# A change to a kernel

A Trainium2 kernel in Tile. Each change is traced through the code before it is run; then its result is given, and at the end why.

## The inputs

From the reference program:

~~~python
kernel_name = 'mk_cond_seq_d1_seqx_r2_a43de0'
~~~

The reference program's inputs, by name, type and shape:

~~~text
x: float32 [16, 512, 512]
cond_1024: float32 [16, 512]
mask_BxSxSx11_ik0: int32 [16, 512, 512, 11]
L0_cond_W_self: float32 [512, 1024]
L0_cond_b_self: float32 [512]
L0_cond_w_bias: float32 [11]
L0_cond_b_bias: float32 []
L0_cond_Wq: float32 [2, 512, 512]
L0_cond_bq: float32 [2, 512]
L0_cond_Wk: float32 [2, 512, 512]
L0_cond_bk: float32 [2, 512]
L0_cond_Wout: float32 [2, 16, 32, 512]
L0_cond_bout: float32 [2, 512]
~~~

## The kernel

This version passes the check below. Parts that the changes do not touch are left out, as marked.

~~~python
from contextlib import ExitStack
import concourse.bass as bass
import concourse.tile as tile
from concourse import mybir
from concourse._compat import with_exitstack
F32 = mybir.dt.float32
I32 = mybir.dt.int32
AF = mybir.ActivationFunctionType
ALU = mybir.AluOpType
AX = mybir.AxisListType
P = 128
NEG = -9000000000000000.0
# ... lines 13 to 33 left out
):
    nc = tc.nc
    B, F, N = xT.shape
    NG, L = adj.shape[3], adj.shape[4]
    H, DH = 16, 32
    C = F // P
    HL = P // DH
    NT = N // P
    BM = B * NG
    S = 2 * NG
    W = H * S
    ND = NG - 1
    WD = H * 2 * ND
    R = P // HL
    HN = (N - NG) // 2
    SCALE = float(1.0 / DH**0.5)
    PSUM = bass.MemoryType.PSUM
    DRAM = bass.MemoryType.DRAM
    const = ctx.enter_context(tc.tile_pool(name="const", bufs=1))
    dram = ctx.enter_context(tc.tile_pool(name="dram", bufs=1, space=DRAM))
    late = ctx.enter_context(tc.tile_pool(name="late", bufs=1))
    load = ctx.enter_context(tc.tile_pool(name="load", bufs=2))
    sfp = ctx.enter_context(tc.tile_pool(name="sfp", bufs=3))
# ... lines 57 to 64 stand in the diff
    qw = const.tile([P, C, B], F32, name="qw")
    qwD = const.tile([P, 2, B], F32, name="qwD")
    wb_sb = const.tile([P, L], F32, name="wb_sb")
    bb_sb = const.tile([P, 1], F32, name="bb_sb")
    kvn = const.tile([P, C, BM], F32, name="kvn")
    near = [const.tile([P, C, WD], F32, tag=f"g{i}", name=f"g{i}") for i in range(2)]
    own = const.tile([P, HL - 1, 2], F32, name="own")
    cq_d = dram.tile([B, H, 2, NG], F32, name="cq_d")
    EARLY = 5
    parts_of = ((0, EARLY), (EARLY, B))
    vw_d = [dram.tile([2, C, (hi - lo) * NG, P], F32, name=f"vw_d{lo}") for lo, hi in parts_of]
    bd_d = [dram.tile([C, hi - lo, 32, HL + 1, DH], F32, name=f"bd_d{lo}") for lo, hi in parts_of]
    g_d = dram.tile([C * C, P, B - 2, WD // C], F32, name="g_d")
    nz_d = dram.tile([B, N], F32, name="nz_d")
    xs, xns, rss, adjs, nzs, sfs, cqs, gs, vds, ves = [{} for _ in range(10)]
    adds, fulls, wts, outs, held, conds, prods = {}, {}, {}, [], [None] * 3, {}, {}
    sums, parts, done = {}, {}, {}
    ksums, fsums, terms, weighs, smalls, cqD, nzD, outsum, outt, whole = [{} for _ in range(10)]
    def behind(one, other):
        if other is not None:
            info = mybir.DependencyInfo(mybir.DependencyClass.Sync, mybir.DependencyReason.DATA)
            tc.add_manual_dep(one.ins, other.ins.name, info, reason="loads in turn")
    def load_x(b, ks=range(C), ins=None):
        if ks[0] == 0:
            if b % 4 == 3:
                t = late.tile([P, B, HL, 2, ND], F32, tag="st", name=f"x{b}").rearrange("p b h d m -> p (b h d m)")
                xs[b] = t[:, : C * N].rearrange("p (c n) -> p c n", c=C)
            else:
                xs[b] = load.tile([P, C, N], F32, tag=f"x{b % 4}", name=f"x{b}", bufs=1)
        at = slice(ks[0], ks[-1] + 1)
        behind(nc.sync.dma_start(xs[b][:, at], xT[b].rearrange("(c p) n -> p c n", p=P)[:, at]), ins)
    def load_xn(b, h, ins=None, js=slice(0, 2)):
        if js.start == 0:
            xns[b, h] = load.tile([P, 2, F], F32, tag="xn", name=f"xn{b}_{h}")
        rows = xn[b].rearrange("(p h j) f -> p h j f", h=2, j=2)[:, h]
        behind(nc.sync.dma_start(xns[b, h][:, js], rows[:, js]), ins)
    def load_adj(b, h, ins=None, ts=slice(0, 2)):
        if ts.start == 0:
            adjs[b, h] = load.tile([P, 2, S * L], I32, tag="adj", name=f"adj{b}_{h}", bufs=3)
        a = adj[b, h * 2 * P : (h + 1) * 2 * P].rearrange("(t p) d m l -> p t (d m l)", p=P)
        behind(nc.sync.dma_start(adjs[b, h][:, ts], a[:, ts]), ins)
    def load_cq(b, ins=None):
        cqs[b] = load.tile([P, 2, HL, S], F32, tag="cq", name=f"cq{b}")
        for p in range(2):
            behind(nc.sync.dma_start(
                cqs[b][bass.ts(p, P // 2)].rearrange("p c h m -> p (c h m)"),
                cq_d[b : b + 1, bass.ts(p, H // 2)].rearrange("b h d m -> b (h d m)").partition_broadcast(P // 2),
            ), ins if p == 0 else None)
    def load_keys(b, ks=range(C), ins=None):
        if ks[0] == 0:
            gs[b] = const.tile([P, C, WD], F32, tag=f"g{b % 2}", name=f"g{b}", bufs=1)
        src = g_d[:, :, b - 2]
        at = slice(C * ks[0], C * (ks[-1] + 1))
        to = gs[b].rearrange("p c (a w) -> p (c a) w", a=C)[:, at]
        behind(nc.sync.dma_start(to, src.rearrange("x p w -> p x w")[:, at]), ins)
    def load_values(b, ins=None, home=None):
        pool, tag = home or (gp, "vd")
        vds[b] = pool.tile([P, 2, HL + 1, DH], F32, tag=tag, name=f"vd{b}", bufs=1)
        for a in range(HL):
            of = bd_d[b >= EARLY][a // 2 * 2 : a // 2 * 2 + 2, b if b < EARLY else b - EARLY]
            behind(nc.sync.dma_start(
                vds[b][bass.ts(a, R)].rearrange("p c j g -> p c (j g)"), of.rearrange("c r j g -> r c (j g)")
# ... lines 127 to 137 left out
    def apart(b, home=None):
        pool, tag = home or (gp, "ve")
        ves[b] = pool.tile([P, 2, HL - 1, 2, DH], F32, tag=tag, name=f"ve{b}", bufs=1)
        for c in range(2):
            nc.gpsimd.tensor_mul(
                ves[b][:, c], vds[b][:, c, 1:HL].unsqueeze(2).to_broadcast([P, HL - 1, 2, DH]),
                own.unsqueeze(3).to_broadcast([P, HL - 1, 2, DH]),
            )
    def blocks(n):
# ... lines 147 to 149 left out
        for e in range(HL):
            for i in range(2):
                j = (e * S) // 32 + i
                for d in range(2):
                    lo = max(e * S + d * NG, 32 * j)
                    hi = min(e * S + (d + 1) * NG, 32 * j + 32)
                    if lo < hi:
                        m, r = lo - e * S - d * NG, lo - 32 * j
                        found.append((bb[:, r : r + hi - lo, j], vv[d, :, m : m + hi - lo, e]))
        return found
    def spill(n, queue=nc.sync):
        for _ in range(n):
            queue.dma_start(*copies.pop(0))
# ... lines 163 to 170 left out
    def store_nz(b):
        nc.sync.dma_start(nz_d[b].rearrange("(p j) -> p j", j=4), rss.pop((b, "flag")))
    def load_nz(b, ins=None):
        nzs[b] = load.tile([P, N], F32, tag="nz", name=f"nz{b}")
        behind(nc.sync.dma_start(nzs[b], nz_d[b : b + 1].partition_broadcast(P)), ins)
    def row_sums(b):
        t = rss[b] = load.tile([P, 2, F], F32, tag="xn", name=f"rx{b}")[:, 0]
        nc.gpsimd.tensor_add(t, xs[b][:, 0], xs[b][:, 1])
# ... lines 179 to 185 stand in the diff
        nc.vector.tensor_scalar(nzs[b], ps[:, :N], 0.0, None, ALU.not_equal)
    def weight_sums():
        (a11, a12), (a21, a22) = [[ws_v[:, 2 * j : 2 * j + 2, bass.ts(i, F // 2)] for j in range(2)] for i in range(2)]
        s1, s2, s3, s4 = (ws_s[:, i] for i in range(4))
        nc.gpsimd.tensor_add(s1, a21, a22)
# ... lines 191 to 193 left out
    def half(l):
        return slice(NG + l * HN, NG + (l + 1) * HN)
    def x_block(b, j, l):
        return xs[b][:, 2 * j : 2 * j + 2, half(l)]
    def x_sum(b, n):
        if b > 0:
            t = xsum.tile([P, 2, HN], F32, tag=f"t{n}", name=f"t{b}_{n}")
        else:
            if n == 1:
                held[0] = sfp.tile([P, C, N], F32, tag="sf", name="t0")
            t = held[0][:, n - 1, : 2 * HN].rearrange("p (k n) -> p k n", k=2)
        sums[b, n] = t
        one, two = {
# ... lines 207 to 211 left out
        done["xsum"] = nc.gpsimd.tensor_sub(t, one, two)
    def product(b, n):
# ... lines 214 to 218 left out
            5: (0, lambda: sums[b, 1]),
            6: (1, lambda: sums[b, 2]),
            7: (2, lambda: sums[b, 3]),
        }[n]
        x = x()
# ... lines 224 to 230 stand in the diff
                    at = i * P + a * P // 2
                    if isinstance(w, tuple):
                        lhs = ws_v[:, 2 * w[1] + k, bass.ds(w[0] * F // 2 + at, P // 2)]
                    else:
                        lhs = ws_s[:, w, k, bass.ds(at, P // 2)]
                    to = parts[b, home][bass.ts(a, P // 2)]
                    nc.tensor.matmul(
                        to[:, bass.ts(i, HN)], lhs, x[:, k], start=first and i + k == 0,
                        stop=last and i + k == 2, skip_group_check=True,
                    )
                    if last and i + k == 2:
                        nc.tensor.matmul(
                            to[:, 2 * HN :], lhs, x[:, k, : 512 - 2 * HN], start=False, stop=True, skip_group_check=True
                        )
    def partial(b, f, l):
        to = block(b, f, l)
        for i in range(2):
            done["partial"] = nc.vector.scalar_tensor_tensor(
                to[:, i], nzs[b][:, half(l)], qw[:, 2 * f + i, b : b + 1], parts[b, "a"][:, bass.ts(i, HN)],
                ALU.mult, ALU.add,
            )
    def block(b, f, l):
        return sfs[b][:, 2 * f : 2 * f + 2, half(l)]
    def joined(b, key, f, l):
        done["joined"] = nc.vector.tensor_add(
            block(b, f, l), parts[b, key][:, : 2 * HN].rearrange("p (i n) -> p i n", i=2), block(b, f, l)
# ... lines 257 to 260 left out
    def mask_mul(b, h, labels=range(11)):
        a = adjs[b, h].rearrange("p t (m l) -> p (t m) l", l=L)
        if labels[0] == 0:
            prods[b, h] = (msk if h == 0 or b == 0 else xsum).tile(
                [P, 2 * S, L + 1], F32, tag="prod", name=f"prod{b}_{h}", bufs=1
# ... lines 266 to 273 left out
    def mask_count(b, h):
        a = adjs[b, h]
        cond = msk.tile([P, 2 * S], F32, tag="cond", name=f"cond{b}_{h}")
        done["count"] = nc.vector.tensor_reduce(cond, a.rearrange("p t (m l) -> p (t m) l", l=L), AX.X, ALU.add)
        nc.gpsimd.tensor_scalar(prods[b, h][:, :, L], cond, 0.0, NEG, ALU.is_le, ALU.mult)
    def mask_sum(b, h):
        add = conds[b, h] = msk.tile([P, 2 * S], F32, tag="add", name=f"add{b}_{h}")
        done["masks"] = nc.vector.tensor_reduce(add, prods.pop((b, h)), AX.X, ALU.add)
        adds[b, h] = msk.tile([P, HL, S], F32, tag=f"both{h}", name=f"both{b}_{h}")
    def mask_spread(b, h, quarters=range(4)):
        add = conds[b, h]
        for a in quarters:
            p, u = bass.ts(a // 2, P // 2), a % 2
            done["spread"] = nc.scalar.copy(
                adds[b, h][p].rearrange("p (t u) m -> p t u m", u=2)[:, :, u],
                add[bass.ts(u, P // 2)].rearrange("p (t m) -> p t m", t=2),
            )
# ... lines 291 to 294 left out
    def key_sum(b, n, engine=nc.gpsimd):
# ... lines 296 to 298 left out
        elif n < 3:
            ksums[b, n] = xsum.tile([P, 2, 2, WD // HL], F32, tag=f"k{n}", name=f"k{b}_{n}")
        to, one, two = {
# ... lines 302 to 306 left out
        done["ksum"] = engine.tensor_sub(to, one, two)
    def feat_sum(b, n, engine=nc.gpsimd):
        if n < 4:
            fsums[b, n] = xsum.tile([P, 2, N // 2], F32, tag=f"f{n}", name=f"f{b}_{n}")
# ... lines 311 to 313 left out
        to, one, two = {
# ... lines 315 to 318 left out
        done["fsum"] = engine.tensor_sub(to, one, two)
    def pair(name, n):
        return ps_s.tile([P, HL, N // 2], F32, tag=f"s{n % 2}", name=name, bufs=1)
    def wide(t):
        return t[:, :, : HL * S]
    def score_terms(slot, of, keys, ks, first=0, groups=range(4)):
        for g in groups:
            for k in ks:
                for p in range(2):
                    nc.tensor.matmul(
                        slot(g)[bass.ts(p, P // 2), : HL * S].rearrange("p (h m) -> p h m", m=NG)[:, :, 1:],
                        of(k)[:, bass.ds(first + g * P // 2, P // 2)],
                        keys(k, p).rearrange("p (h m) -> p h m", m=ND),
                        start=False, stop=k == ks[-1], skip_group_check=True,
                    )
    def score_product(b, n):
        of, keys, to = {
# ... lines 336 to 343 left out
        score_terms(lambda g: terms[b, to][:, g], lambda k: of[:, k], lambda k, q: keys[:, k, q], range(2))
# ... lines 345 to 348 left out
    def split(t):
        return t.rearrange("p g (h m) -> p g h m", m=S)
# ... lines 351 to 353 left out
    def seed_d(b):
        terms[b, "d"] = pair(f"ps_d{b}", b + 1)
        nc.scalar.activation(split(wide(terms[b, "d"])), by_node(b, 0), AF.Copy)
    def seed_c(b):
        terms[b, "c"] = accs.tile([P, HL, N // 2], F32, tag="c", name=f"ps_c{b}")
        nc.scalar.activation(wide(terms[b, "c"]), cqD[b].unsqueeze(1).to_broadcast([P, HL, HL * S]), AF.Copy)
    def full_block(b, c, l):
        t = (msk, xsum)[c].tile([P, 2 * S, L + 1], F32, tag="prod", name=f"full{b}_{c}{l}", bufs=1)
        t = whole[c, l] = t.rearrange("p m l -> p (m l)")[:, : HL * HL * S].rearrange("p (g w) -> p g w", g=HL)
        nc.gpsimd.tensor_add(split(t), cqs[b][:, c].unsqueeze(1).to_broadcast([P, HL, HL, S]), by_node(b, l))
    def seed_block(b, c, l, tiles):
        terms[c, l] = tiles
        n = HL // len(tiles)
        for i, t in enumerate(tiles):
# ... lines 368 to 374 left out
    def weigh_plain(b, c, l, i=0):
# ... lines 376 to 380 left out
        mx = soft.tile([P, n, per // HL], F32, tag="mx", name=f"mx{b}_{c}{l}{i}")
        nc.vector.tensor_reduce(mx, f, AX.X, ALU.max)
        at = weighs[b, c, l][:, bass.ts(i, n)]
# ... lines 384 to 387 left out
    def total_part(b, c, l, i):
        f = weighs[b, c, l][:, bass.ts(i, 2)].rearrange("p g (h m) -> p (g h) m", m=NG)
        sm = soft.tile([P, per // 2], F32, tag="sm", name=f"sm{b}_{c}{l}{i}")
        smalls[i] = terms[c, l][i][:, 0, bass.ds(HL * S, per // 2)] if i else sm
        nc.vector.tensor_reduce(sm, f, AX.X, ALU.add)
        nc.vector.reciprocal(smalls[i], sm)
    def normal_part(b, c, l, i, engine):
        f = weighs[b, c, l][:, bass.ts(i, 2)].rearrange("p g (h m) -> p (g h) m", m=NG)
        engine.tensor_mul(f, f, smalls.pop(i).unsqueeze(2).to_broadcast([P, per // 2, NG]))
# ... lines 397 to 400 left out
    def key_bias(b):
        cqD[b] = msk.tile([P, HL * S], F32, tag="cqD", name=f"cqD{b}", bufs=1)
        c0, c1 = (cqs[b][:, c].rearrange("p h m -> p (h m)") for c in range(2))
        nc.gpsimd.tensor_sub(cqD[b], c1, c0)
    def new_block(b, c, l):
        t = weighs[b, c, l] = soft.tile([P, HL, HL * S], F32, tag="w", name=f"w{b}_{c}{l}", bufs=4)
        return t
    def taken(b, c, l, ins=None):
        behind(nc.scalar.activation(new_block(b, c, l), wide(terms[b, "a"]), AF.Copy), ins)
    def masked(b, c, l):
        t = split(weighs[b, c, l])
        done["masked"] = nc.gpsimd.tensor_add(t, t, by_node(b, l))
    def lowered(b, c, l):
        done["lowered"] = nc.vector.tensor_add(
            split(new_block(b, c, l)), split(wide(terms[b, "a"])), by_node(b, l)
        )
    def joined_with(b, key, c, l):
        t = weighs[b, c, l]
        done["mixed"] = nc.vector.tensor_add(t, wide(terms[b, key]), t)
    def heads(t):
        return t.rearrange("p g (h m) -> p (g h) m", m=NG)
    per = HL * H // 2
    def weigh(b, c, l, engine=None):
        f = heads(weighs[b, c, l])
        if engine is None:
            mx = terms[b + (c < l), "d"][:, 2 * c + l, bass.ds(HL * S, per)]
        else:
            mx = soft.tile([P, per], F32, tag="mx", name=f"mx{b}_{c}{l}")
# ... lines 429 to 433 left out
    def total(b, c, l):
        sm = smalls[b, c, l] = soft.tile([P, per], F32, tag="sm", name=f"sm{b}_{c}{l}")
        nc.vector.tensor_reduce(sm, heads(weighs[b, c, l]), AX.X, ALU.add)
        done["sum"] = nc.vector.reciprocal(sm, sm)
    def normal(b, c, l):
        f = heads(weighs[b, c, l])
        done["normal"] = nc.gpsimd.tensor_mul(
            f, f, smalls.pop((b, c, l)).unsqueeze(2).to_broadcast([P, per, NG])
        )
    def turn(b, c, l):
        if b not in wts:
            wts[b] = work.tile([P, 2, 2, W], F32, tag="wt", name=f"wt{b}")
        done["turn"] = nc.vector.transpose(wts[b][:, c, l], weighs.pop((b, c, l)).rearrange("p g w -> p (g w)"))
    def new_outs(b, homes=None):
        homes = homes or ((accs, "f0"), (accs, "f1"), (accs, "c"))
        tiles = [
            pool.tile([P, 1 + (tag[0] != "f"), 512], F32, tag=tag, name=f"ps_o{b}_{tag}", bufs=1) for pool, tag in homes
# ... lines 451 to 457 left out
    def attend(b, spans=((0, 0, 2 * HL), (1, 0, 2 * HL)), banks=range(HL)):
        ve = ves[b].rearrange("p c j i g -> p c (j i g)")
        pairs, ones = ((1, 2, 1), (5, 2, 3)), ((0, 1, 0), (3, 1, 2), (4, 1, 2), (7, 1, 4))
        runs = (ones, spans[:1]), (pairs, spans), (ones, spans[1:])
        for c, lo, hi, at, n, j in [(*span, *of) for group, those in runs for span in those for of in group]:
            for a in banks:
                r = bass.ts(a, R)
                nc.tensor.matmul(
                    outsum[b][a][bass.ds(at // 2 * DH, n * DH), bass.ds(c * N // 2 + lo * R, (hi - lo) * R)].rearrange(
                        "p (n r) -> p n r", r=R
                    ),
                    ve[r, c, bass.ds((at - 1) * DH, n * DH)] if 0 < j < HL else vds[b][r, c, j],
                    wts[b][r, c].rearrange("p l (g w) -> p (l g) w", g=HL)[:, lo:hi, bass.ts(j, 32)],
                    start=False, stop=n == 1 + (c == 0), skip_group_check=True,
# ... lines 472 to 474 left out
    def finish(b, a):
        if b not in outt:
            outt[b] = work.tile([P, C, N], F32, tag="o", name=f"o{b}", bufs=1)
# ... lines 478 to 481 left out
    def relieve(b, a):
        if b not in outt:
            outt[b] = work.tile([P, C, N], F32, tag="o", name=f"o{b}", bufs=1)
        to = spread_out(outt[b], a)
        nc.scalar.activation(to, outsum[b][a].rearrange("p (c n r) -> p c n r", c=2, r=R), AF.Relu)
    def residual(b, a):
        to = spread_out(outt[b], a)
        nc.gpsimd.tensor_add(to, to, spread_out(xs[b], a))
    def end(b, p, c, engine, us=slice(0, 2)):
        to, of = (
            t[:, 2 * p + c].rearrange("p (n u r) -> p u n r", u=2, r=R)[:, us] for t in (outt[b], xs[b])
        )
        ps = ends[b][p][:, us, bass.ts(c, N // 2)].rearrange("p u (n r) -> p u n r", r=R)
        if engine is nc.vector:
            for u in range(us.stop - us.start):
                nc.vector.scalar_tensor_tensor(to[:, u], ps[:, u], 0.0, of[:, u], ALU.max, ALU.add)
        elif engine is nc.scalar:
            nc.scalar.activation(to, ps, AF.Relu)
        else:
            engine.tensor_add(to, to, of)
    def add_rows(b, p, c, engine):
        to = outt[b][:, 2 * p + c]
        engine.tensor_add(to, to, xs[b][:, 2 * p + c])
    def store(b, cs, ins=None):
        for c in cs:
            behind(nc.sync.dma_start(out[b, bass.ts(c, P)], outt[b][:, c]), ins)
    def feed_a(b):
        t, _ = parts[b] = [accs.tile([P, 512], F32, tag=f"f{i}", name=f"ps_f{b}_{i}") for i in range(2)]
        for i in range(2):
            nc.scalar.activation(t[:, bass.ts(i, HN)], nzs[b][:, half(0)], AF.Copy, scale=qw[:, 2 + i, b : b + 1])
    def feed_d(b):
        for i in range(2):
            nc.scalar.activation(
                parts[b][1][:, bass.ts(i, HN)], nzs[b][:, half(0)], AF.Copy, scale=qwD[:, i, b : b + 1]
            )
    def flag_difference(b):
        nzD[b] = xsum.tile([P, HN], F32, tag="nzD", name=f"nzD{b}")
        nc.gpsimd.tensor_sub(nzD[b], nzs[b][:, half(1)], nzs[b][:, half(0)])
    def feed_c(b):
        for i in range(2):
            nc.scalar.activation(parts[b][1][:, bass.ts(i, HN)], nzD[b], AF.Copy, scale=qw[:, 2 + i, b : b + 1])
    def feed(b, j):
        return parts[b][j][:, : 2 * HN].rearrange("p (i n) -> p i n", i=2)
    def self_product(b, n):
# ... lines 526 to 535 left out
        for i in range(2):
            for k in range(2):
                for a in range(2):
                    at = i * P + a * P // 2
                    if isinstance(w, tuple):
                        lhs = ws_v[:, 2 * w[1] + k, bass.ds(w[0] * F // 2 + at, P // 2)]
                    else:
                        lhs = ws_s[:, w, k, bass.ds(at, P // 2)]
                    nc.tensor.matmul(
                        parts[b][n in (2, 3, 5)][bass.ts(a, P // 2), bass.ts(i, HN)], lhs, x[:, k],
                        start=False, stop=k == 1, skip_group_check=True,
                    )
    def self_sum(b, n):
        if n < 4:
            sums[b, n] = xsum.tile([P, 2, HN], F32, tag=f"t{n}", name=f"t{b}_{n}")
        to, one, two = {
# ... lines 552 to 556 left out
        done["xsum"] = nc.gpsimd.tensor_sub(to, one, two)
    def self_copy(b, f, l):
        done["copied"] = nc.scalar.activation(block(b, f, l), feed(b, 0), AF.Copy)
    def self_join(b, f, l):
        done["joined"] = nc.vector.tensor_add(block(b, f, l), feed(b, 1), block(b, f, l))
    def self_lift(b):
        for i in range(2):
            done["lift"] = nc.vector.scalar_tensor_tensor(
# ... lines 565 to 571 stand in the diff
        kvT = sp.tile([P, C, BM], F32, name="kvT")
        q_sb = sp.tile([P, C, B], F32, name="q_sb")
        sel = sp.tile([P, B], F32, name="sel")
        bs_sb = sp.tile([P, C], F32, name="bs_sb")
        bk_sb = sp.tile([P, 2, C], F32, name="bk_sb")
        bq_sb = sp.tile([P, 2, C], F32, name="bq_sb")
        bqw = sp.tile([P, 2, C], F32, name="bqw")
        bqbd = sp.tile([P, 2, C, DH], F32, name="bqbd")
        ones = sp.tile([P, P], F32, name="ones")
        br_sb = sp.tile([P, F], F32, name="br_sb")
        ws_q = load.tile([P, C, F], F32, tag="x2", name="ws_q", bufs=1)
        wk_sb = [sfp.tile([P, C, F], F32, tag="sf", name=f"wk{d}") for d in range(2)]
        kvD = sfp.tile([P, C, N], F32, tag="sf", name="kvD")[:, :, : B * ND]
        with tc.tile_pool(name="setup_k", bufs=1) as sk:
# ... lines 586 to 589 left out
            ps_q = ps_s.tile([P, 2, 512], F32, tag="s0", name="ps_q4", bufs=1)
            for a in range(HL):
                nc.vector.memset(ps_q[:, 0, bass.ts(a, F // HL)], 0.0)
            for c in range(C):
                nc.vector.memset(bqbd[:, :, c], 0.0)
            nc.gpsimd.memset(sel, 0.0)
            for k in range(C):
                nc.gpsimd.affine_select(
# ... lines 598 to 604 stand in the diff
                queue.dma_start(sb, src.rearrange("(c p) f -> p c f", p=P))
            def kv_rows(k):
                rows(xkv[:, k : k + 1], xkvT[bass.ts(k, P)])
            def weight_rows(k, queue):
                rows(ws_v[:, k : k + 1], wsT[bass.ts(k, P)], queue)
            for k in range(C - 1):
# ... lines 611 to 622 left out
            for d in range(2):
                rows(wq_sb[:, d], wq[d])
            nc.sync.dma_start(br_sb, b_row.partition_broadcast(P))
            load_x(0)
            nc.sync.dma_start(wb_sb, w_bias.partition_broadcast(P))
            load_adj(0, 0)
            nc.sync.dma_start(bq_sb, bq)
            nc.sync.dma_start(bb_sb, b_bias.partition_broadcast(P))
# ... lines 631 to 642 stand in the diff
                        kv_ps[fc][bass.ts(a, w), :BM], ws_v[:, k, bass.ds(fc * P + a * w, w)], xkv[:, k],
                        start=(k == 0), stop=(k == C - 1),
                    )
            for k in range(C - 1):
                for fc in range(C - (k == C - 2)):
                    kv_terms(fc, k, 2 * R)
            for k in range(C):
                nc.tensor.matmul(
                    ps_q[bass.ds(k * DH, B), 0], q_sb[:, k], ws_q[:, k], start=True, stop=True
                )
            ps_n = ps_s.tile([P, 2, 512], F32, tag="s1", name="ps_nk", bufs=1)[:, 0]
# ... lines 654 to 659 left out
            for c in range(C):
                for a in range(HL):
                    nc.tensor.matmul(
                        ps_q[bass.ts(a, R), 1, bass.ts(c, B)], q4[:, bass.ds(c * P + a * R, R)], sel, start=True, stop=True
                    )
            ps_w = ps_q[:, 1, : C * B].rearrange("p (c b) -> p c b", b=B)
            nc.scalar.copy(qw, ps_w)
            for fc, k in ((1, 3), (2, 3), (3, 2), (3, 3)):
                kv_terms(fc, k)
            for fc in range(C):
                qp = sk.tile([P, B, NG], F32, tag="qp", name=f"qp{fc}", bufs=4)
                engine = nc.gpsimd if fc else nc.vector
                engine.tensor_mul(
                    qp, nzk.rearrange("p (b m) -> p b m", m=NG),
                    (qw if fc else ps_w)[:, fc].unsqueeze(2).to_broadcast([P, B, NG]),
                )
                nc.vector.tensor_add(
                    kvn[:, fc], kv_ps[fc][:, :BM], qp.rearrange("p b m -> p (b m)")
# ... lines 678 to 684 stand in the diff
            nc.vector.tensor_sub(qwD, qw[:, :2], qw[:, 2:])
            weight_sums()
            row_sums(0)
# ... lines 688 to 694 stand in the diff
                        nc.tensor.matmul(
                            ps[bass.ts(a, R), : B * ND], wk_sb[d][:, k, bass.ds(jc * P + a * R, R)], kvD[:, k],
                            start=(k == 0), stop=(k == C - 1),
                        )
                if len(ks) == C:
                    key_end(d, jc)
            def key_end(d, jc):
                by = bk_sb[:, d, jc : jc + 1]
                nc.vector.tensor_scalar(khD[:, d * C + jc], of[d, jc][:, : B * ND], by, by, ALU.add, ALU.subtract)
            early = ps_s.tile([P, 2, 512], F32, tag="s0", name="ps_k", bufs=1)
            of = {(d, 0): early[:, d] for d in range(2)}
            def bias_terms(d, c):
                t = msk.tile([P, H * S], F32, tag="full", name=f"bqt{d}{c}")[:, :F]
                nc.vector.scalar_tensor_tensor(
                    t, wq_sb[:, d, c], 1.0, br_sb, ALU.mult, ALU.mult, accum_out=bqw[:, d, c : c + 1],
                )
            def biases():
                nc.vector.tensor_add(bqw, bqw, bq_sb)
                for hl in range(HL):
                    nc.scalar.activation(
                        bqbd[bass.ts(hl, DH), :, :, hl], bqw[bass.ts(hl, DH)], AF.Copy, scale=SCALE
# ... lines 716 to 722 stand in the diff
                        start=True, stop=True,
                    )
# ... lines 725 to 731 stand in the diff
                    nc.gpsimd.dma_start(
                        cq_d[:, bass.ts(c, HL), d].rearrange("b h m -> h b m"),
                        t[c * DH : c * DH + HL].rearrange("p (b m) -> p b m", m=NG),
                    )
            ended = []
# ... lines 737 to 743 stand in the diff
                        nc.tensor.matmul(
                            ps[bass.ds(i * rows + a * R, R)], kvT[:, k, bass.ds(t * P + a * R, R)], wo_sb[d][:, k],
                            start=(k == 0), stop=(k == C - 1),
                        )
                if k == C - 1:
                    ended.append((t, ds, ps))
            def value_pieces():
                while ended:
                    t, ds, ps = ended.pop()
                    rows = min(P, BM - t * P)
                    if (t, ds) == (1, (1,)):
                        v = load.tile([P, 2, S * L], F32, tag="adj", name="v11", bufs=3).rearrange("p t w -> p (t w)")[:, :F]
                    else:
                        v = msk.tile([P, H * S], F32, tag="full", name=f"v{t}{ds[0]}")[:, :F]
                    nc.vector.scalar_tensor_tensor(v, br_sb, 0.5, ps, ALU.mult, ALU.add)
                    for i, d in enumerate(ds):
                        edge = EARLY * NG
                        for n, lo, hi in ((0, 0, edge), (1, edge, rows)) if t == 0 else ((1, 0, rows),):
                            nc.gpsimd.dma_start(
                                vw_d[n][d, :, bass.ds(t * P + lo - n * edge, hi - lo)].rearrange("c r w -> r c w"),
                                v[bass.ds(i * rows + lo, hi - lo)].rearrange("p (c w) -> p c w", c=C),
# ... lines 765 to 804 stand in the diff
                            )
                        nc.sync.dma_start(g_d[C * fc + hg], st[:, 2:].rearrange("p b h d m -> p b (h d m)"))
            def block_product(n):
                product(0, n)
                f, args = {
# ... lines 810 to 813 left out
                f(*args)
            steps = {
                "b": [(biases, ())],
                "c": [(bias_scores, (d,)) for d in range(2)],
                "m": [(bias_terms, (d, c)) for c in range(C) for d in range(2)],
                "n": [(row_flags, (b,)) for b in range(2)],
                "p": [(block_product, (n,)) for n in (1, 2, 6, 7, 5, 4, 3)],
# ... lines 821 to 840 stand in the diff
                        key_rows(*rest[r], (k,))
                if C - 1 in ks:
# ... lines 843 to 905 stand in the diff
                    load_cq(1)
    accs = ctx.enter_context(tc.tile_pool(name="ps_loop", bufs=1, space=PSUM))
    soft = ctx.enter_context(tc.tile_pool(name="soft", bufs=2))
    gp = ctx.enter_context(tc.tile_pool(name="gp", bufs=1))
    xsum = ctx.enter_context(tc.tile_pool(name="xsum", bufs=1))
    work = ctx.enter_context(tc.tile_pool(name="work", bufs=2))
    with tc.manual_schedule():
# ... lines 913 to 916 left out
        for b in range(B - 1):
            one, two, more, further = b > 0, b > 1, b + 1 < B, b + 2 < B
            def at(yes, f, *args):
                if yes:
                    f(*args)
            score_product(b, 1)
            key_sum(b, 2)
            at(one, weigh, b - 1, 0, 1)
# ... lines 925 to 927 left out
            elif more:
# ... lines 929 to 940 left out
            if more:
# ... lines 942 to 944 left out
            if more:
                feed_d(b + 1)
                self_sum(b + 1, 2)
            at(one, key_bias, b)
            at(more, flag_difference, b + 1)
            score_product(b, 2)
            at(one, expo, b - 1, 0, 1)
            for q in range(2, 4):
                at(two, finish, b - 2, q)
            at(two, store, b - 2, range(1, 2), done.get(("out", 3)))
            at(b == 1, load_xn, 3, 1)
            at(two, turn, b - 1, 1, 0)
            at(two, store, b - 2, range(2, 3), done.get("turn"))
# ... lines 958 to 960 left out
            if more:
                at(one, mask_mul, b + 1, 0, range(0, 4))
# ... lines 963 to 967 left out
            if more:
                at(one, load_keys, b + 1, range(1, 2), done["weigh"])
# ... lines 970 to 973 left out
                at(one, mask_mul, b + 1, 0, range(4, 7))
            at(b == 1, self_join, b + 1, 0, 0)
            if one:
# ... lines 977 to 981 left out
            if more:
# ... lines 983 to 986 left out
                mask_mul(b + 1, 0, range(7 if one else 0, 11))
            if b != 1:
                total(b, 0, 0)
                at(one and more, load_keys, b + 1, range(2, 3), done["sum"])
# ... lines 991 to 999 left out
            at(one and more, load_keys, b + 1, range(3, 4), done["sum" if b == 1 else "lowered"])
            at(two, turn, b - 1, 0, 1)
            at(two and more, load_cq, b + 1, done.get("turn"))
            at(two, apart, b - 1)
            if more:
                self_product(b + 1, 6)
                self_lift(b + 1)
                at(further, load_x, b + 2, range(1), done["lift"])
                mask_count(b + 1, 0)
            if b == 1:
                turn(0, 0, 1)
                load_cq(2, done["turn"])
            at(further, load_x, b + 2, range(1, 2), done["count"])
            turn(b, 0, 0)
            at(further, load_x, b + 2, range(2, 3), done["turn"])
# ... lines 1015 to 1021 left out
            if more:
                mask_sum(b + 1, 0)
                at(further, load_x, b + 2, range(3, 4), done["masks"])
# ... lines 1025 to 1031 left out
            at(0 < b < B - 3, load_xn, b + 3, 0, done["mixed"], slice(0, 1))
            at(0 < b and further, store_nz, b + 2)
            weigh(b, 1, 1)
            at(0 < b < B - 3, load_xn, b + 3, 0, done["weigh"], slice(1, 2))
            if more:
# ... lines 1037 to 1044 left out
            at(more, mask_mul, b + 1, 1, range(6, 11))
# ... lines 1046 to 1049 left out
            if more:
                at(b == 1, apart, 0)
                at(b != 1 and further, key_sum, b + 1, 1)
                mask_spread(b + 1, 0)
                mask_count(b + 1, 1)
                at(0 < b < B - 3, load_xn, b + 3, 1, done["count"], slice(0, 1))
                self_join(b + 1, 1, 1)
                at(0 < b < B - 3, load_xn, b + 3, 1, done["joined"], slice(1, 2))
# ... lines 1058 to 1066 left out
            at(further, load_adj, b + 2, 0, done["mixed"], slice(0, 1 + (b == 0)))
            weigh(b, 1, 0)
            at(one, new_outs, b - 1)
            at(one, seed_out, b - 1, 2)
            at(one, seed_out, b - 1, 3)
            expo(b, 1, 0)
            def rounds(b):
                turn(b, 1, 1)
                at(further, load_adj, b + 2, 0, done["turn"], slice(1, 2))
# ... lines 1076 to 1142 left out
        load_values(b, home=(xsum, "k1"))
# ... lines 1144 to 1209 left out
def kernel(**inputs):
# ... lines 1211 to 1217 left out
    B, N, F = x.shape
    NG = 20
# ... lines 1220 to 1240 left out
    arrays, args = {}, []
    for name, a in host.items():
        a = np.ascontiguousarray(a)
        arrays[f"in_{name}"] = a
        args.append(nc.dram_tensor(f"in_{name}", a.shape, mybir.dt.from_np(a.dtype), kind="ExternalInput").ap())
    args.append(nc.dram_tensor("out_T", (B, F, N), F32, kind="ExternalOutput").ap())
# ... lines 1247 to 1250 left out
~~~

## The check

Each version is built for the chip and then run in the instruction-level simulator with its race detector on. The run must end, and the outputs must be finite and agree with the reference within bounds. A version can fail by a data race, a semaphore race, a deadlock, NaN or inf, wrong values, a read of memory that it has not written, or a refusal by the build. The simulator fills memory that was never written with NaN and refuses most reads of bytes that still belong to an earlier tile. Tile gives a tile its slot at its first write; tiles of one tag take their slots in the order in which the code first writes them, while other ready work may be reordered; a deadlock over slots is found when the kernel is built.

## Change 1, to the kernel above

~~~diff
--- before.py
+++ after.py
@@ -57,8 +57,8 @@
     msk = ctx.enter_context(tc.tile_pool(name="msk", bufs=2))
     ps_s = ctx.enter_context(tc.tile_pool(name="ps_s", bufs=2, space=PSUM))
     acc = {}
-    def bank(name):
-        return acc["pool"].tile([P, 512], F32, tag="acc", name=name)
+    def bank(name, i):
+        return acc["pool"].tile([P, 512], F32, tag=f"acc{i}", name=name)
     ctx.enter_context(tc.manual_schedule())
     ws_v = const.tile([P, C, F], F32, name="ws_v")
     ws_s = const.tile([P, 4, 2, F // 2], F32, name="ws_s")
@@ -179,7 +179,7 @@
         for k in range(2, C):
             nc.gpsimd.tensor_add(t, t, xs[b][:, k])
     def row_flags(b):
-        ps = bank(f"ps_nz{b}")
+        ps = bank(f"ps_nz{b}", 1)
         for a in range(HL):
             nc.tensor.matmul(ps[bass.ts(a, R), :N], ones[:, :R], rss[b], start=True, stop=True)
         nzs[b] = load.tile([P, N], F32, tag="nz", name=f"nz{b}")
@@ -224,7 +224,7 @@
         home = "d" if n == 2 else "c" if n in (3, 5) else "a"
         first, last = n in (1, 2, 5), n in (2, 3, 4)
         if first:
-            parts[b, home] = bank(f"ps_{home}{b}")
+            parts[b, home] = bank(f"ps_{home}{b}", int(home == "a"))
         for i in range(2):
             for k in range(2):
                 for a in range(2):
@@ -565,7 +565,7 @@
                 block(b, 0, 1)[:, i], nzs[b][:, half(1)], qwD[:, i, b : b + 1],
                 parts[b][0][:, bass.ts(i, HN)], ALU.mult, ALU.add,
             )
-    with tc.tile_pool(name="setup", bufs=1) as sp, tc.tile_pool(name="ps_acc", bufs=4, space=PSUM) as acc["pool"]:
+    with tc.tile_pool(name="setup", bufs=1) as sp, tc.tile_pool(name="ps_acc", bufs=1, space=PSUM) as acc["pool"]:
         wq_sb = sp.tile([P, 2, C, F], F32, name="wq_sb")
         wo_sb = [sp.tile([P, C, F], F32, name="wo0")]
         khD = sp.tile([P, 2 * C, B * ND], F32, name="khD")
@@ -598,7 +598,8 @@
                     out=sel, in_=sel, pattern=[[-1, B]], compare_op=ALU.not_equal, fill=1.0,
                     base=-k * DH, channel_multiplier=1,
                 )
-            warm = bank("ps_warm")
+            extra = acc["pool"].tile([P, 2, 512], F32, tag="t2", name="ps_kv")
+            warm = extra[:, 1]
             for _ in range(6):
                 nc.tensor.matmul(warm[:, :P], ones, ones, start=True, stop=True)
             def rows(sb, src, queue=nc.sync):
@@ -631,12 +632,10 @@
             wo_sb.append(load.tile([P, C, F], F32, tag="x2", name="wo1", bufs=1))
             for d in range(2):
                 rows(wo_sb[d], woT[d])
-            load_x(1)
-            load_adj(0, 1)
             nc.gpsimd.tensor_add(rsk, xkv[:, 0], xkv[:, 1])
             for k in range(2, C):
                 nc.gpsimd.tensor_add(rsk, rsk, xkv[:, k])
-            kv_ps = [bank(f"ps_kv{fc}") for fc in range(C)]
+            kv_ps = [*(bank(f"ps_kv{fc}", fc) for fc in range(2)), extra[:, 0], extra[:, 1]]
             def kv_terms(fc, k, w=R):
                 for a in range(P // w):
                     nc.tensor.matmul(
@@ -678,7 +677,7 @@
                 )
                 each = kvn[:, fc].rearrange("p (b m) -> p b m", m=NG)
                 nc.vector.tensor_sub(
-                    kvD[:, fc].rearrange("p (b m) -> p b m", m=ND), each[:, :, 1:],
+                    kvD[:, fc].rearrange("p (m b) -> p b m", b=B), each[:, :, 1:],
                     each[:, :, :1].to_broadcast([P, B, ND]),
                 )
                 nc.scalar.activation(kvT[:, fc], kvn[:, fc], AF.Identity, bias=bs_sb[:, fc : fc + 1])
@@ -688,7 +687,7 @@
             own_rows()
             def key_rows(d, jc, ks=range(C)):
                 if ks[0] == 0 and (d, jc) not in of:
-                    of[d, jc] = bank(f"ps_k{d}{jc}")
+                    of[d, jc] = bank(f"ps_k{d}{jc}", d)
                 ps = of[d, jc]
                 for k in ks:
                     for a in range(HL):
@@ -716,7 +715,7 @@
                     )
         with tc.tile_pool(name="setup_g", bufs=3) as sg:
             def bias_scores(d):
-                ps = bank(f"ps_c{d}")
+                ps = bank(f"ps_c{d}", 1)
                 for c in range(C):
                     nc.tensor.matmul(
                         ps[bass.ts(c, DH), : B * ND], bqbd[:, d, c], khD[:, d * C + c],
@@ -725,7 +724,7 @@
                 t = stages["c"][:, d, :BM]
                 nc.scalar.copy(
                     t.rearrange("p (b m) -> p b m", m=NG)[:, :, 1:],
-                    ps[:, : B * ND].rearrange("p (b m) -> p b m", m=ND),
+                    ps[:, : B * ND].rearrange("p (m b) -> p b m", b=B),
                 )
                 nc.gpsimd.tensor_add(t, t, bb_sb.to_broadcast([P, BM]))
                 for c in range(C):
@@ -737,7 +736,7 @@
             def values(t, ds, k):
                 rows = min(P, BM - t * P)
                 if k == 0:
-                    held[1 + t // 2] = bank(f"ps_v{t}{ds[0]}")
+                    held[1 + t // 2] = bank(f"ps_v{t}{ds[0]}", int((t, ds) == (0, (1,))))
                 ps = held[1 + t // 2]
                 for i, d in enumerate(ds):
                     for a in range(rows // R):
@@ -765,40 +764,38 @@
                             )
             stages = {"c": load.tile([P, 2, F], F32, tag="xn", name="c")}
             nc.gpsimd.memset(stages["c"][:, :, :BM], 0.0)
-            def keys(runs):
-                pairs = [ps_s.tile([P, 2, 512], F32, tag=f"s{i}", name=f"ps_g{runs[0]}{i}", bufs=1) for i in range(2)]
-                at = 0
-                for fc, hg, d, lo, hi in runs:
-                    n = (hi - lo) * ND
-                    for hl in range(HL):
-                        r = bass.ts(hl, DH)
-                        nc.tensor.matmul(
-                            pairs[hl // 2][:, hl % 2, at : at + n], wq_sb[r, d, hg, bass.ts(fc, P)],
-                            khD[r, d * C + hg, lo * ND : hi * ND], start=at == 0, stop=True, skip_group_check=True,
-                        )
-                    at += n
-                if not units and runs is bursts[-1]:
-                    for hl in range(HL):
-                        r = bass.ts(hl, DH)
-                        nc.tensor.matmul(
-                            pairs[hl // 2][:, hl % 2, at:], wq_sb[r, 0, 0, :P], khD[r, 0, : 512 - at],
-                            start=False, stop=True, skip_group_check=True,
-                        )
-                at = 0
-                for fc, hg, d, lo, hi in runs:
-                    n = (hi - lo) * ND
+            def keys(n):
+                runs = bursts[n]
+                pairs = [ps_s.tile([P, 2, 512], F32, tag=f"s{i}", name=f"ps_g{n}{i}", bufs=1) for i in range(2)]
+                both = acc["pool"].tile([P, 2, 512], F32, tag="t2", name=f"ps_g{n}2") if n + 1 < len(bursts) else None
+                each = [sorted(runs, key=lambda run: hl % 2 == (run[5] > 0)) for hl in range(HL)]
+                gone = [0] * HL
+                while any(each):
+                    hl = min((hl for hl in range(HL) if each[hl]), key=lambda hl: gone[hl])
+                    fc, hg, d, lo, hi, more, at = each[hl].pop(0)
+                    r, w = bass.ts(hl, DH), (hi - lo) * B
+                    gone[hl] += w
+                    to = both[:, hl // 2, bass.ds(hl % 2 * 256 + at, w)] if more else pairs[hl // 2][:, hl % 2, bass.ds(at, w)]
+                    one = nc.tensor.matmul(
+                        to, wq_sb[r, d, hg, bass.ts(fc, P)], khD[r, d * C + hg, lo * B : hi * B],
+                        start=at == 0 and not (more and hl % 2), stop=True, skip_group_check=True,
+                    )
+                    if more:
+                        behind(one, done.get(("key", hl - 1)) if hl % 2 and at == 0 else None)
+                        done["key", hl] = one
+                for fc, hg, d, lo, hi, more, at in runs:
                     if (fc, hg) not in stages:
                         stages[fc, hg] = (late if hg == C - 1 else sg).tile([P, B, HL, 2, ND], F32, tag="st", name=f"st{fc}{hg}")
                     st = stages[fc, hg]
                     for half in range(2):
-                        to = st[:, lo:hi, bass.ts(half, 2), d].rearrange("p b h m -> p h b m")
-                        of = pairs[half][:, :, at : at + n].rearrange("p h (b m) -> p h b m", m=ND)
+                        to = st[:, :, bass.ts(half, 2), d, lo:hi].rearrange("p b h m -> p h m b")
+                        of = both[:, half].rearrange("p (h w) -> p h w", h=2) if more else pairs[half]
+                        of = of[:, :, bass.ds(at, (hi - lo) * B)].rearrange("p h (m b) -> p h m b", b=B)
                         if half == 0:
                             nc.scalar.activation(to, of, AF.Copy, scale=SCALE)
                         else:
                             nc.vector.tensor_scalar(to, of, SCALE, None, ALU.mult)
-                    at += n
-                    if d == 1 and hi == B:
+                    if d == 1 and hi == ND:
                         for b in range(2):
                             nc.gpsimd.tensor_copy(
                                 near[b][:, fc, bass.ts(hg, WD // C)], st[:, b].rearrange("p h d m -> p (h d m)")
@@ -821,20 +818,18 @@
                 "v": [(values, (t, (d,), k)) for t in range(2) for d in range(2) for k in range(C)],
                 "w": [(values, (2, (0, 1), k)) for k in range(C)],
             }
-            plan = "mmvv bvv vvc vvc vvn vvw vw vw wn p p p p p p p".split()
-            units = [(fc, hg, d, b) for fc in range(C) for hg in range(C) for d in range(2) for b in range(B)]
+            plan = "mm mmm mmmvvv vvv vvvb cvvv vvc vvn wwwn wp pp pp pp".split()
+            units = [(fc, hg, d, m) for fc in range(C) for hg in range(C) for d in range(2) for m in range(ND)]
             bursts = []
-            while units:
-                runs = []
-                for fc, hg, d, b in units[: 25 + (len(bursts) % 5 < 3)]:
-                    if runs and runs[-1][:3] == (fc, hg, d):
-                        runs[-1] = (*runs[-1][:4], b + 1)
+            for lo in range(0, len(units), 48):
+                bursts.append([])
+                for i, (fc, hg, d, m) in enumerate(units[lo : lo + 48]):
+                    more, at = i // 32, i % 32 * B
+                    if at and bursts[-1][-1][:3] == (fc, hg, d):
+                        bursts[-1][-1][4] = m + 1
                     else:
-                        runs.append((fc, hg, d, b, b + 1))
-                del units[: 25 + (len(bursts) % 5 < 3)]
-                bursts.append(runs)
+                        bursts[-1].append([fc, hg, d, m, m + 1, more, at])
             rest = [(d, hg) for hg in range(C) for d in range(2)]
-            first = None
             for rs, ks in (((0, 2), (0, 1)), ((1, 3), (0, 1)), ((0, 1), (2, 3)), ((2, 3), (2, 3))):
                 for k in ks:
                     for r in rs:
@@ -843,63 +838,57 @@
                     for r in rs:
                         key_end(*rest[r])
             del rest[:4]
-            for n, runs in enumerate(bursts):
-                for i in range(len(rest)):
-                    if (i < 1 and n > 0) or any(fc == 0 and (d, hg) == rest[0] for fc, hg, d, _, _ in runs):
-                        key_rows(*rest.pop(0))
-                if n in (3, 4):
-                    values(*steps["v"].pop(0)[1])
+            for n in range(len(bursts)):
                 if n == 0:
                     bo_rows = [load.tile([P, N], F32, tag="nz", name=f"bo{d}") for d in range(2)]
                     for d in range(2):
                         nc.sync.dma_start(bo_rows[d], bout[d : d + 1].partition_broadcast(P))
-                keys(runs)
-                if n == 8:
+                keys(n)
+                if n == 1:
+                    load_x(1)
+                if n == 2:
+                    load_adj(0, 1)
+                if n == 5:
                     mask_count(0, 0)
-                if n == 14:
+                if n == 9:
                     mask_count(0, 1)
-                if n == 17:
+                if n == 11:
                     mask_sum(0, 1)
-                value_pieces()
-                if rest:
-                    for kind in "mm" if n else ():
-                        f, args = steps[kind].pop(0)
-                        f(*args)
-                    continue
-                if n == 7:
+                if n < 2:
+                    for _ in range(2):
+                        key_rows(*rest.pop(0))
+                if n == 4:
                     mask_mul(0, 0)
-                first = n if first is None else first
-                for kind in plan[n - first] if n - first < len(plan) else ():
+                for kind in plan[n]:
                     f, args = steps[kind].pop(0)
                     f(*args)
                     if kind == "w":
                         value_pieces()
-                if n == first:
+                value_pieces()
+                if n == 2:
                     for d in range(2):
                         nc.gpsimd.tensor_add(br_sb, br_sb, bo_rows[d])
-                if n > first:
-                    value_pieces()
-                if n == 10:
-                    mask_sum(0, 0)
-                    load_cq(0)
-                if n == 9:
+                if n == 5:
                     row_sums(1)
                     copies = blocks(0)
-                if n > 13:
+                if n == 6:
+                    mask_sum(0, 0)
+                if 5 < n < 12:
                     spill(1, nc.gpsimd)
                     spill(1)
-                if n == 11:
+                if n == 7:
+                    load_cq(0)
                     mask_mul(0, 1)
                     new_self(0)
                     for i in range(1, 5):
                         x_sum(0, i)
-                if 10 < n < 15:
-                    mask_spread(0, 0, (n - 11,))
-                if n == 16:
+                if 6 < n < 9:
+                    mask_spread(0, 0, (2 * n - 14, 2 * n - 13))
+                if n == 10:
                     gs.update(enumerate(near))
                     key_sum(0, 1)
                     load_adj(1, 0)
-                if n == 18:
+                if n == 11:
                     mask_spread(0, 1)
                     key_bias(0)
                     load_adj(1, 1)
~~~

### Trace

**1. Hunks in order.**
- `bank(name, i)`: tag `acc{i}` in place of one rotating `acc`.
- `row_flags`: acc1. `product`: home "a" on acc1, "c" and "d" on acc0.
- `ps_acc` gets bufs=1.
- `extra` has tag `t2`, two banks, and holds warm and kv 2 and 3. kv 0 and 1 are on acc0 and acc1.
- `load_x(1)` and `load_adj(0, 1)` move into the bursts.
- `kvD`, and so `khD`, is laid out (m b). `bias_scores` reads that layout.
- `key_rows`: acc{d}. `bias_scores`: acc1. `values`: acc0, except (0,(1,)) on acc1.
- `keys(n)`: 48 units a burst, a third pair `both`, a manual dependence, filler matmuls removed.
- - New burst list, new `plan`, `if n ==` steps renumbered.

**2. Sizes.** NG=20, ND=19, C=4, HL=4, R=32. The 256-column split and `values(2, (0, 1), k)` with 64 rows fit B=16, BM=320, so B is taken as 16; N=512 from `adj`. PSUM: s0 and s1 take 4 banks, acc0 and acc1 one each, t2 two, total 8. It fits.

**3. Bursts.** Units: 4·4·2·19 = 608. 608/48 gives 12 full bursts and one of 32, so 13. `plan` has 13 words. Letters: m 2+3+3=8; v 3+3+3+3+2+2=16; b 1; c 2; n 2; w 3+1=4; p 1+2+2+2=7. Each equals its list. The last burst has `more`=0 throughout, matching `n + 1 < len(bursts)`. Whether the prefix comparison merges neighbours or leaves one-unit runs, columns and values are the same.

**4. Layout.** `kvD[:, fc]` viewed as p b m with b innermost takes `each[:, :, 1:]`, [P,16,19] on both sides. `khD` columns lo·16 to hi·16 are therefore m-major. The evacuation splits (m b), giving p h m b, against `st[:, :, 2 heads, d, lo:hi]` as p h m b. Shapes agree. Head hl sits at `both[:, hl//2, hl%2*256+at]`; the reader takes `both[:, half]`, h=hl%2. Consistent. `d == 1 and hi == ND` fires once per (fc, hg).

**5. Are keys ready?** Burst 0 covers hg0 and ten units of hg1 d0: done beforehand. Burst 1 (units 48 to 95) reaches hg2 d1; (0,2) and (1,2) are made after `keys(0)`. Burst 2 reaches hg3; (0,3) and (1,3) follow `keys(1)`. Ready.

**6. Row tiles in one bank.** Heads 0 and 1 use row tiles 0 and 32 and now share bank `both[:, 0]`. The Trainium skill's PSUM page says two TensorE writes from different row tiles into one bank collide. Do they overlap? Even heads sort `more` first: 256 columns, then 512. Odd heads do 512 first, then 256. The loop picks the smallest `gone`, so an odd head starts `more` at gone=512, when every even head has gone ≥512 and has issued all its `more` work. Its first one (at == 0, since i=32 always opens a run) carries `behind(one, done[("key", hl-1)])`, class Sync, on the even head's last. Matmuls complete in order, so that covers all earlier ones. The next burst's `both` waits for its predecessor's readers. Closed, given that a Sync edge yields a wait.

**7. Written bits.** The even head's start=True clears the bank; the odd head's start=False then finds columns 256 to 511 clear and overwrites. The order is fixed by step 6. Later the loop seeds banks from ScalarE and accumulates with start=False, which needs bits set. The last s0/s1 burst writes 32·16=512 columns, so the filler is not needed. Burst 11 sets all 512 of both t2 banks. acc1 ends with ps_a, acc0 with ps_c, each widened to 512 by the `last` branch. All eight banks end fully set.

**8. acc slots.** v00 ends at n=3 (acc0) while v01 starts on acc1; `value_pieces` reads v00 before v10 opens acc0 at n=4. v01 is read at the end of n=4, before c at n=5 (acc1). v10 is read at the end of n=5, before v11 at n=6. v11 is read at the end of n=7, before w at n=8. w is read inside its own step at n=9. c at n=6 and the flags at n=7 and 8 read at once, before p at n=9. ps_a then keeps acc1. ps_d to ps_c on acc0 needs d read before product 5; the deciding table in `block_product` is left out, though one function follows each product.

**9. t2 at the start.** kv 2 and 3 are read in the fc loop before `keys(0)`; warm was never read. Fine.

**10. Tag xn, two slots.** rx0 and "c" hold both. `row_sums(1)` at n=5 wants a third, while rx0's last reader is `row_flags(0)` at n=7. Deadlock? GpSimd stops at rx1. Must PE have GpSimd work issued later to reach n=7? Bursts 6 and 7 fill st tiles 7 to 9 and begin 10; tile 10 needs tile 6 released, and tile 6 ended in burst 5, its near copies before rx1. Even its evacuation is not needed by that matmul. ps_c1 is released by a ScalarE copy; v10's piece was issued before `row_sums(1)`. The nz slots were freed by the n=2 adds. So PE arrives and GpSimd resumes. Is a first write ahead of the old tile's last read accepted? Yes: wo1 is loaded into tag x2 before the ps_q matmuls read `ws_q`. `row_flags(1)` at n=8 then follows rx1. No cycle, only a stall.

**11. Renumbered steps.** All m are done by n=2, then br_sb gets bout, and the first piece is at n=3. b (n=4) precedes c. mask_mul(0,0) 4, count 5, sum 6, spreads 7 and 8; mask_mul(0,1) 7, count 9, sum 11, spread 11. cq_d is written at n=5 and 6, loaded at 7. load_x(1) at 1 precedes 5; load_adj(0,1) at 2 precedes 7. adj: adj0_0, adj0_1, v11 fill three slots; adj1_0 at n=10 follows count(0,0). Spills: 6 bursts × 2 = 12, as in the old n=14 to 19. They read part 0 (rows below 100), stored at n=3 and 4. `key_sum(0, 1)` at n=10 sees 528/38 = 13 whole tiles; before, at n=16, 436/32 = 13 too. x_sum at n=7 takes sf slots after the last `key_rows` at n=1.

**12. Weighing.** No fault is established. The riskiest access is the odd heads' write into the even heads' bank, closed by `behind(one, done.get(("key", hl - 1)) ...)`; next are the rx1 slot and the unseen read of ps_d. The forecast is a pass.

Verdict before the run: it passes the check (chance of passing: 77 in 100).

### Result

The version failed with a data race.

~~~text
PsumBankConflict: PSUM bank conflict (core 0): PE WRITE(ps_g02_375) and the earlier PE WRITE(ps_g02_375) both use PSUM bank 4, partitions 0-31, and nothing orders them: the earlier instruction is PE instruction #197 and engine PE is only synchronized with PE instructions through #132. PSUM collision: two Tensor Engine matmuls from different row tiles (stationary operands at SBUF partitions 0 and 32, tiling mode 32x128) write the same PSUM bank quadrant (partitions 0-127 and 0-127) without ordering. The PE array runs different row tiles of one tiling mode concurrently; on trn2 this is NRT error 1004 (PSUM_COLLISION) at 4 or more fp32 columns per matmul and silently wrong sums at 1-2 columns.
Prior Instruction I-436 :  PE Matmult out=[dt.float32@ps_g02_375_set+240:[[1024, 128], [1, 16]]] in=[dt.float32@khD_102_set+448:[[2432, 32], [1, 16]], dt.float32@wq_sb_100_set+512:[[4096, 32], [1, 128]]] start_tensor_calc=False stop_tensor_calc=True tile_size=(32, 128) tile_position=(0, 0) 
Current Instruction I-505 :  PE Matmult out=[dt.float32@ps_g02_375_set+256:[[1024, 128], [1, 16]]] in=[dt.float32@khD_102_set+79248:[[2432, 32], [1, 16]], dt.float32@wq_sb_100_set+133120:[[4096, 32], [1, 128]]] start_tensor_calc=False stop_tensor_calc=True tile_size=(32, 128) tile_position=(32, 0) 
~~~

## Trying a fix

Step 6 of the trace named this hazard and took it as closed, on the condition that a Sync edge yields a wait. I-436, row tile 0, is head 0's last `more` write (columns 240 to 255); I-505, row tile 32, is head 1's first, at 256. The edge built by `behind` joined them, yet PE was synchronized only through #132, short of #197. A repair needs a wait through another engine.

~~~diff
--- before.py
+++ after.py
@@ -777,11 +777,12 @@
                     gone[hl] += w
                     to = both[:, hl // 2, bass.ds(hl % 2 * 256 + at, w)] if more else pairs[hl // 2][:, hl % 2, bass.ds(at, w)]
+                    gate = None
+                    if more and hl % 2 and at == 0:
+                        gate = nc.scalar.copy(sel[:, hl // 2 : hl // 2 + 1], both[:, hl // 2, 255:256])
                     one = nc.tensor.matmul(
                         to, wq_sb[r, d, hg, bass.ts(fc, P)], khD[r, d * C + hg, lo * B : hi * B],
                         start=at == 0 and not (more and hl % 2), stop=True, skip_group_check=True,
                     )
-                    if more:
-                        behind(one, done.get(("key", hl - 1)) if hl % 2 and at == 0 else None)
-                        done["key", hl] = one
+                    behind(one, gate)
                 for fc, hg, d, lo, hi, more, at in runs:
                     if (fc, hg) not in stages:
~~~

The copy reads column 255, which the even head's last `more` matmul writes, so ScalarE waits for PE; the odd head's first write then waits for ScalarE. Matmuls complete in order, so one gate per bank suffices. `sel` has served its printed matmuls and costs no space. PE now also waits for earlier ScalarE work; up to burst 7 none of the printed part needs the GpSimd work stalled at rx1. A later fault may still be hidden. Chance of passing: 72 in 100.

The patched version passed the check.

The pass confirms that a ScalarE read of column 255 between the two heads' writes orders them; it was not run on a chip. The fault is cured. The automatic wait and `behind(one, gate)` were not tested apart. "A repair needs a wait through another engine" is too narrow: a real PE wait on the earlier matmul's completion would order them too. The run-merging comparison, list against tuple, remains to mend.

## Why change 1 failed

The deciding rule, in the message and on the Trainium skill's PSUM page, is that different row tiles of one tiling mode writing one bank quadrant need explicit ordering. Before the change, `pairs[hl // 2][:, hl % 2, ...]` gave each head its own bank.

Likely the Sync edge between two TensorE matmuls was left to queue order; the code that would turn it into a wait is not printed.

Harm on a chip is unclear. Software must order such writes, but 68 matmuls to other banks stand between the two reported, so this pair need not overlap (not run).

The trace in hindsight. Step 6 found the right bank, heads, pair and dependence, then ended "Closed, given that a Sync edge yields a wait". That condition was the whole question, and step 12 dropped it. A request between two TensorE matmuls needed evidence of an emitted wait. "Matmuls complete in order" was a true step: it lets a wait on the even head's last write cover the earlier ones, as the patched version's gate does. It does not supply the wait itself.

Step 3 left open whether runs merge. The printed code decides it: `bursts[-1][-1][:3] == (fc, hg, d)` compares a list with a tuple, always false, so every run is 16 columns. The message agrees: width 16, and from head 0's 16th matmul to head 1's 33rd is 17·4+1 = 69 ids. Columns stay right, so that slip is not the fault.

To carry over. When a change makes matmuls of different row tiles of one tiling mode write one PSUM bank in the same 32-partition quadrant, check that a wait or an explicit drain really stands between them. A manual Sync edge hung directly from the second matmul to the first was not enough here, while an order that passed through a ScalarE read of the first head's columns was.
